# A change to a kernel

A Trainium2 kernel in raw Bass for eight cores. Each change is traced through the code before it is run; then its result is given, and at the end why.

## The inputs

From the reference program:

~~~python
kernel_name = 'mk_seq_preln_d1_jaxref_4096_e9c594'
~~~

The reference program's inputs, by name, type and shape, before any split over the cores:

~~~text
L0_attn_hidden_states: float32 [1, 8192, 4096]
L0_attn_Wq: float32 [4096, 4096]
L0_attn_Wk: float32 [4096, 1024]
L0_attn_Wv: float32 [4096, 1024]
L0_attn_Wo: float32 [4096, 4096]
L0_ffn_qw_gate: int32 [11008, 4096]
L0_ffn_qw_up: int32 [11008, 4096]
L0_ffn_qw_down: int32 [4096, 11008]
L0_ffn_s_gate: float32 [11008, 32]
L0_ffn_z_gate: float32 [11008, 32]
L0_ffn_s_up: float32 [11008, 32]
L0_ffn_z_up: float32 [11008, 32]
L0_ffn_s_down: float32 [4096, 86]
L0_ffn_z_down: float32 [4096, 86]
~~~

## The kernel

This version passes the check below. Parts that the changes do not touch are left out, as marked.

~~~python
import math
import numpy as np
import ml_dtypes
import concourse.bass as bass
import concourse.mybir as mybir
from concourse.bass_utils import run_bass_kernel_spmd
F32 = mybir.dt.float32
BF16 = mybir.dt.bfloat16
I32 = mybir.dt.int32
AF = mybir.ActivationFunctionType
ALU = mybir.AluOpType
AX = mybir.AxisListType
NCORES = 8
S = 8192
H = 4096
TOK = 1024
HALO = 512
LTOK = TOK + HALO
NHT = H // 128
NH = 32
NKV = 8
HD = 128
GQ = NH // NKV
II = 11008
NIT = II // 128
SCALE = 1.0 / math.sqrt(HD)
EPS = 1e-5
THETA = 10000.0
KB = 1024
SBUF_BASE = 16512
NEG = -1e30
NKVS = 2 * NKV
NSL = NKVS + NH + 32
NRING = NSL - 4
STEPS = [(s, c) for c in range(3) for s in range(3)]
STEPS += [(s, c) for s in range(3, NKVS) for c in range(3)]
NST = len(STEPS)
EV = [("t", t) for t in range(4)]
EV += [("s", 0), ("t", 4), ("s", 1), ("t", 5), ("s", 2), ("t", 6), ("t", 7)]
EV += [("s", 3), ("t", 8), ("s", 4), ("t", 9), ("s", 5), ("t", 10), ("t", 11)]
EV += [("s", i) for i in range(6, NST)]
NAS = NKV * 8 * GQ
FILL = [(tt, dt) for lo, hi in ((0, 16), (16, 28)) for tt in range(2) for dt in range(lo, hi)]
FILL += [(tt, dt) for tt in range(2, 8) for dt in range(28)]
NPRE = 32
PT = [32, 32, 22]
P0 = [0, 32, 64]
DCH = [[(0, 16), (16, 32)], [(0, 16), (16, 32)], [(0, 16), (16, 22)]]
DSUB = [[(0, 32)], [(0, 32)], [(0, 16), (16, 20), (20, 22)]]
CW = 16 * 128
NQ = 4
NB = 5
WHERE = []
# ... lines 54 to 56 left out
NCH = len(WHERE)
def gu_chunk(j, c):
    r = min(j // 32, 2)
    return r * NHT * 2 + j * 4 + c
def dn_chunk(m, c):
    return sum(PT[:m // NHT + 1]) * 4 + m * 2 + c
def cv(buf, a, b):
    return buf.ap().rearrange("p (k i) -> p k i", i=128)[:, a:b, :]
def pt_bank(n):
    return n % 5 % 2
def row_buf(t):
    return (t % 4, t // 4 + 1) if t < 10 else (t % 2, 4)
def row_of(t):
    return HALO + t * 128 if t < 8 else (t - 8) * 128
def first_token(c):
    return (c + 1) % 3 * 512
def fill_at(u):
    return 13 * u // 2
def k_steps(n):
    return len([1 for s, _ in STEPS[:n] if s % 2 == 0])
def v_steps(n):
    return len([1 for s, _ in STEPS[:n] if s % 2 == 1])
def build_program():
    nc = bass.Bass("TRN2", target_bir_lowering=False)
    def dram_in(name, shape, dt):
        return nc.dram_tensor(name, list(shape), dt, kind="ExternalInput").ap()
    def sb(name, shape, dtype, off):
        return nc.alloc_sbuf_tensor_at(name, shape, dtype, offset=SBUF_BASE + int(off))
    def sem(name):
        return nc.alloc_semaphore(name)
    x0s = dram_in("x0s", [LTOK, H], F32)
    w_in = dram_in("w_in", [NSL, 128, H], F32)
# ... lines 89 to 96 left out
    y_t = nc.dram_tensor("y_t", [H, TOK], F32, kind="ExternalOutput").ap()
    scr_x1 = nc.dram_tensor("scr_x1", [TOK, H], BF16, kind="Internal").ap()
    scr_xt = nc.dram_tensor("scr_xt", [NHT, 128, 4, 256], BF16, kind="Internal").ap()
    scr_y = [nc.dram_tensor(f"scr_y{r}", [H, TOK], F32, kind="Internal").ap() for r in range(2)]
    OFF_C = 0
    OFF_M = 12 * KB
    OFF_A = 13.5 * KB
    OFF_SL = 77.5 * KB
    OFF_R = 149.5 * KB
    OFF_W = 181.5 * KB
    tabk = sb("tabk", [128, 2 * LTOK], F32, OFF_C)
    tabq = sb("tabq", [128, 2 * TOK], F32, OFF_C)
    masks = sb("masks", [128, 768], BF16, OFF_C + 8 * KB)
    diag = [sb(f"diag{i}", [128, 128], BF16, OFF_C + 10 * KB + i * 256) for i in range(4)]
    bst2 = sb("bst2", [128, 8 * 48], F32, OFF_C + 10.5 * KB)
    ident = sb("ident", [128, 128], BF16, OFF_M)
    c_zero = sb("c_zero", [128, 1], F32, OFF_M + 256)
    root0 = sb("root0", [128, 1], F32, OFF_M + 1120)
    c_eps = sb("c_eps", [128, 1], F32, OFF_M + 1088)
    bst = [sb(f"bst{i}", [128, 48], F32, OFF_M + 288 + i * 192) for i in range(2)]
    mv = [sb(f"mv{i}", [128, 4], F32, OFF_M + 672 + i * 32) for i in range(2)]
    mv2 = [sb(f"mv2_{i}", [128, 4], F32, OFF_M + 736 + i * 32) for i in range(8)]
    nmx = sb("nmx", [128, 4], F32, OFF_M + 992)
    ssum = sb("ssum", [128, 4], F32, OFF_M + 1024)
    rsum = sb("rsum", [128, 4], F32, OFF_M + 1056)
    xo = sb("xo", [128, NHT * TOK], BF16, OFF_A)
    x1 = sb("x1", [128, 8 * H], BF16, OFF_A)
    x0e = [sb(f"x0e{i}", [128, 512], F32, OFF_A + i * 8 * KB + 6 * KB) for i in range(8)]
    hT = sb("hT", [128, 32 * TOK], BF16, OFF_A)
# ... lines 126 to 129 left out
    rt1k = sb("rt1k", [128, 512], F32, OFF_SL)
    rt2k = sb("rt2k", [128, 512], F32, OFF_SL + 2 * KB)
    vt = [sb(f"vt{i}", [128, 512], BF16, OFF_SL + 4 * KB + i * KB) for i in range(2)]
    xnst = [sb(f"xnst{i}", [128, H], BF16, OFF_SL + 24 * KB + i * 8 * KB) for i in range(2)]
    x0st = [sb(f"x0st{i}", [128, H], F32, OFF_SL + 40 * KB + i * 16 * KB) for i in range(2)]
    x0st += [sb(f"x0st{i + 2}", [128, H], F32, OFF_R + i * 16 * KB) for i in range(2)]
    rt2q = sb("rt2q", [128, 512], F32, OFF_SL + 70 * KB)
    x0c = [sb(f"x0c{i}", [128, 512], F32, OFF_SL + 64 * KB + i * 2 * KB) for i in range(4)]
    xh = sb("xh", [128, NHT * HALO], BF16, OFF_R)
    qT = [sb(f"qT{i}", [128, GQ * TOK], BF16, OFF_R + i * 8 * KB) for i in range(2)]
    probs = [sb(f"probs{i}", [128, 640], BF16, OFF_R + 16 * KB + i * 1280) for i in range(3)]
    pT = [sb(f"pT{i}", [128, 2560], BF16, OFF_R + 16 * KB + 3840 + i * 5 * KB) for i in range(2)]
    rt1q = sb("rt1q", [128, 512], F32, OFF_R + 16 * KB + 3840 + 10 * KB)
# ... lines 143 to 148 left out
    wb = [sb(f"wb{i}", [128, CW], BF16, o_wb[i]) for i in range(NB)]
    szd = [sb(f"szd{i}", [128, 768], F32, OFF_W + 20 * KB + i * 3 * KB) for i in range(2)]
    szg = [sb(f"szg{i}", [128, 512], F32, OFF_C + i * 2 * KB) for i in range(2)]
    yi = [sb(f"yi{i}", [128, TOK], F32, OFF_C + 4 * KB + i * 4 * KB) for i in range(2)]
# ... lines 153 to 156 left out
    yo = [sb(f"yo{i}", [128, TOK], F32, OFF_SL + 64 * KB + i * 4 * KB) for i in range(2)]
    def psum(name, shape, dtype):
        return nc.psum_tensor(name, shape, dtype)
# ... lines 160 to 181 left out
            psum("pp2", [128, TOK], F32) as a2, psum("pp3", [128, TOK], F32) as a3:
        pp = [a3, a2, a0, a1]
    i_ld = sem("i_ld")
    k_ld = sem("k_ld")
    q_ld = sem("q_ld")
    v_pre = sem("v_pre")
    x_ld = [sem(f"x_ld{i}") for i in range(4)]
    v_b = sem("v_b")
    a_sq = sem("a_sq")
    a_n = sem("a_n")
    t_t = sem("t_t")
    v_t = sem("v_t")
    a_t = sem("a_t")
    w_ld = [sem(f"w_ld{i}") for i in range(3)]
    wl_ld = [sem(f"wl_ld{i}") for i in range(4)]
# ... lines 197 to 212 left out
    t_pv = sem("t_pv")
    v_at = sem("v_at")
    x0_ld = [sem(f"x0_ld{i}") for i in range(4)]
    xe_ld = sem("xe_ld")
    t_po = sem("t_po")
    v_po = sem("v_po")
    t_wo = sem("t_wo")
    t_o = sem("t_o")
    v_o = sem("v_o")
    v_os = sem("v_os")
    x_st = sem("x_st")
    xl_st = [sem(f"xl_st{i}") for i in range(8)]
    v_s2 = sem("v_s2")
# ... lines 226 to 234 left out
    v_w = sem("v_w")
    t_w = sem("t_w")
    a_si = sem("a_si")
    v_h = sem("v_h")
    xr_ld = [sem(f"xr_ld{i}") for i in range(2)]
    v_xt = sem("v_xt")
    xt_st = [sem(f"xt_st{i}") for i in range(2)]
    yi_ld = [sem(f"yi_ld{i}") for i in range(2)]
    v_y = sem("v_y")
    y_st = [sem(f"y_st{i}") for i in range(2)]
    xo3 = xo.ap().rearrange("p (k t) -> p k t", t=TOK)
    xh3 = xh.ap().rearrange("p (k t) -> p k t", t=HALO)
    x2nT3 = x2nT.ap().rearrange("p (k t) -> p k t", t=TOK)
    attnT3 = attnT.ap().rearrange("p (h t) -> p h t", t=TOK)
    def xn_dst(t, q):
        if t >= 8:
            return xh3[:, 8 * q:8 * q + 8, (t - 8) * 128:(t - 7) * 128]
        return xo3[:, 8 * q:8 * q + 8, t * 128:(t + 1) * 128]
    def eight(buf):
        return buf.ap().rearrange("p (k t) -> p k t", t=128)
    def xn_chunk(ht, c):
        if c == 2:
            return xh[:, ht * HALO:(ht + 1) * HALO]
        return xo[:, ht * TOK + c * 512:ht * TOK + (c + 1) * 512]
    def load_gu_chunk(sync, n):
        r, _, tile, c = WHERE[n]
        j = P0[r] + tile
        if c == 0:
            sync.dma_start(szg[j % 2][:], szgu_in[j]).then_inc(sg_ld[j % 2], 16)
        sync.dma_start(qw[n % NQ][:], qgu_in[j, c // 2, :, (c % 2) * CW:(c % 2 + 1) * CW]
                       ).then_inc(qw_ld[n % NQ], 16)
    def sp_prog(sync):
        sync.dma_start(ident[:], id_in[:]).then_inc(i_ld, 16)
        for t in range(12):
            b = row_buf(t)[0]
            if t >= 4:
                sync.wait_ge(a_n, t - 3 if t < 10 else t - 1)
            sync.dma_start(x0st[b][:], x0s[row_of(t):row_of(t) + 128, :]).then_inc(x_ld[b], 16)
            if t == 4:
                sync.dma_start(tabk[:], csk_in[:]).then_inc(k_ld, 16)
        sync.wait_ge(v_k, 3 * NKV)
        sync.dma_start(tabq[:], csq_in[:]).then_inc(q_ld, 16)
        sync.dma_start(masks[:], mk_in[:]).then_inc(q_ld, 16)
        sync.wait_ge(t_q, 2 * NH)
        for tt in range(8):
            sync.dma_start(x0e[tt][:], x0s[HALO + tt * 128:HALO + (tt + 1) * 128, 0:512]
                           ).then_inc(xe_ld, 16)
        sync.wait_ge(v_at, 64)
        for i in range(4):
            sync.dma_start(x0c[i][:], x0s[HALO + i * 128:HALO + (i + 1) * 128, 512:1024]
                           ).then_inc(x0_ld[i], 16)
        for i in range(64):
            oc, tt = i // 8, i % 8
            sync.wait_ge(v_o, i + 1)
            sync.dma_start(scr_x1[tt * 128:(tt + 1) * 128, oc * 512:(oc + 1) * 512],
                           x1[:, tt * H + oc * 512:tt * H + (oc + 1) * 512]
                           ).then_inc(x_st if oc < 7 else xl_st[tt], 16)
            if 8 <= i and i + 4 < 64:
                oc, tt = (i + 4) // 8, (i + 4) % 8
                sync.dma_start(x0c[i % 4][:], x0s[HALO + tt * 128:HALO + (tt + 1) * 128,
                                                  oc * 512:(oc + 1) * 512]
                               ).then_inc(x0_ld[i % 4], 16)
            if i == 55:
                load_gu_chunk(sync, 0)
                load_gu_chunk(sync, 1)
        sync.wait_ge(t_o, 64)
        for n in range(2, NCH):
            r, down, tile, c = WHERE[n]
            if n >= NQ:
                sync.wait_ge(v_w, n - NQ + 1)
            if not down:
                j = P0[r] + tile
                if c == 0 and j >= 2:
                    sync.wait_ge(v_w, gu_chunk(j - 2, 3) + 1)
                load_gu_chunk(sync, n)
            else:
                m = r * NHT + tile
                if c == 0:
                    if m >= 2:
                        sync.wait_ge(v_w, dn_chunk(m - 2, 1) + 1)
                    wd = 256 * len(DSUB[r])
                    sync.dma_start(szd[m % 2][:, 0:wd], szd_in[r][tile]).then_inc(sd_ld[m % 2], 16)
                k0, k1 = DCH[r][c]
                sync.dma_start(qw[n % NQ][:, 0:(k1 - k0) * 128],
                               qd_in[r][tile, :, k0 * 128:k1 * 128]).then_inc(qw_ld[n % NQ], 16)
    def row_transposes(tensor, t):
        tensor.wait_ge(a_n, t + 1)
        for q in range(4):
            if t >= 1 and q == 0:
                tensor.wait_ge(v_t, t)
            elif t >= 1:
                tensor.wait_ge(a_t, 3 * (t - 1) + q)
            for i in range(8):
                ht = 8 * q + i
                mm = tensor.transpose(ptr[q][:, i * 128:(i + 1) * 128],
                                      xnst[t % 2][:, ht * 128:(ht + 1) * 128], ident[:])
            mm.then_inc(t_t, 1)
# ... lines 332 to 341 left out
        for ht in range(NHT):
# ... lines 343 to 345 left out
    def v_transposes(tensor, i):
        iv = v_steps(i)
        tensor.wait_ge(a_vt, iv + 1)
        if iv >= 1:
            tensor.wait_ge(v_v, iv)
        for b in range(4):
            mm = tensor.transpose(pvt[:, b * 128:(b + 1) * 128],
                                  vt[iv % 2][:, b * 128:(b + 1) * 128], ident[:])
        mm.then_inc(t_vt, 1)
    def q_part(tensor, e, lo, hi):
# ... lines 356 to 366 left out
        if e % 4 == 3 and hi == 8:
            mm.then_inc(t_q, 1)
    def scores(tensor, s):
        g, qt, hh = s // 32, s // 4 % 8, s % 4
# ... lines 371 to 398 left out
    def attend(tensor, idx):
        g, qt = idx // 8, idx % 8
        tensor.wait_ge(a_pe, 5 * idx + 5)
        p4 = pT[idx % 2].ap().rearrange("p (h j q) -> p h j q", h=GQ, j=5)
        for j in range(5):
            mm = tensor.matmul(pr[1][:], vB[g][:, (qt + j) * 128:(qt + j + 1) * 128], p4[:, :, j, :],
                               start=(j == 0), stop=(j == 4))
        mm.then_inc(t_pv, 1)
    def wo_part(tensor, lo, hi):
        for i in range(lo, hi):
            tt, dt = FILL[i]
            if dt == 0 and tt < 2:
                tensor.wait_ge(v_at, 48)
                tensor.wait_ge(v_rq, 3 * (2 * NH - 1 + tt))
            elif dt == 0:
                tensor.wait_ge(v_po, tt - 1)
# ... lines 415 to 418 left out
            elif tt == 0 and dt % 8 == 0:
                tensor.wait_ge(w_ld[n % 3], 16 * (n // 3 + 1))
            buf = w[n % 3] if dt < 24 else wl[0]
            mm = tensor.matmul(pq[tt % 2][:], attnT[:, dt * TOK + tt * 128:dt * TOK + (tt + 1) * 128],
                               buf[:, dt % 8 * 512:(dt % 8 + 1) * 512],
                               start=(dt == 0), stop=(dt == 27))
            if dt == 27:
                mm.then_inc(t_po, 1)
    def x1_transposes(tensor, tt):
        for q in range(4):
            tensor.wait_ge(a_n2 if q < 2 else v_n2, tt + 1)
            if tt == 7 and q >= 2:
                tensor.wait_ge(v_o, 64)
            elif tt >= 1:
                tensor.wait_ge(v_t2 if q % 2 == 0 else a_t2, 2 * (tt - 1) + q // 2 + 1)
            for i in range(8):
                ht = 8 * q + i
                mm = tensor.transpose(ptn[tt][q][:, i * 128:(i + 1) * 128],
                                      x1[:, tt * H + ht * 128:tt * H + (ht + 1) * 128], ident[:])
            mm.then_inc(t_t2, 1)
    def pe_prog(tensor):
        tensor.wait_ge(i_ld, 16)
        late = None
        for kind, i in EV:
            if kind == "t":
                row_transposes(tensor, i)
            else:
# ... lines 446 to 479 left out
        for tt in range(8):
            if tt < 2:
                tensor.wait_ge(v_po, 7 + tt)
            for dt in range(28, NHT):
                mm = tensor.matmul(po[tt][:], attnT[:, dt * TOK + tt * 128:dt * TOK + (tt + 1) * 128],
                                   wl[0][:, dt % 8 * 512:(dt % 8 + 1) * 512],
                                   start=(dt == 28), stop=(dt == NHT - 1))
            mm.then_inc(t_o, 1)
        for oc in range(1, 7):
            for kq in range(4):
                n = NKVS + NH + 4 * oc + kq
                tensor.wait_ge(w_ld[(n - 1) % 3], 16 * ((n - 1) // 3 + 1))
                for tt in range(8):
                    if kq == 0:
# ... lines 494 to 500 left out
                    if kq == 3:
                        mm.then_inc(t_o, 1)
                    elif tt == 7:
                        mm.then_inc(t_wo, 1)
        for i in range(4):
            tensor.wait_ge(wl_ld[i], 32 if i == 0 else 16)
        for tt in range(8):
            tensor.wait_ge(v_o, 48 + tt + 1 if tt < 2 else 56 + tt - 1)
            for dt in range(NHT):
                mm = tensor.matmul(po[tt % 2][:],
                                   attnT[:, dt * TOK + tt * 128:dt * TOK + (tt + 1) * 128],
                                   wl[dt // 8][:, dt % 8 * 512:(dt % 8 + 1) * 512],
                                   start=(dt == 0), stop=(dt == NHT - 1))
            mm.then_inc(t_o, 1)
            if tt >= 1:
                if tt == 1:
                    tensor.wait_ge(v_o, 54)
                x1_transposes(tensor, tt - 1)
        tensor.wait_ge(v_w, 1)
        tensor.wait_ge(v_o, 56)
        for hf in range(2):
            if hf == 1:
                x1_transposes(tensor, 7)
            tensor.wait_ge(v_t2, 8 * (hf + 1))
            tensor.wait_ge(a_t2, 8 * (hf + 1))
            for k in range(16):
                mm = tensor.matmul(pp[0][:, hf * 512:(hf + 1) * 512], wb[0][:, k * 128:(k + 1) * 128],
                                   x2nT[:, k * TOK + hf * 512:k * TOK + (hf + 1) * 512],
                                   start=(k == 0), stop=False)
        mm.then_inc(t_w, 1)
        tensor.wait_ge(v_o, 64)
        for n in range(1, NCH):
            r, down, tile, c = WHERE[n]
            tensor.wait_ge(v_w, n + 1)
            if not down:
                j = P0[r] + tile
# ... lines 537 to 539 left out
                elif c == 0 and r >= 1:
                    tensor.wait_ge(v_y, r * NHT - 2 + 2 * tile)
                for k in range(16):
                    kk = (c % 2) * 16 + k
                    for hf in range(2):
                        mm = tensor.matmul(pst[:, hf * 512:(hf + 1) * 512],
                                           wb[n % NB][:, k * 128:(k + 1) * 128],
                                           x2nT[:, kk * TOK + hf * 512:kk * TOK + (hf + 1) * 512],
                                           start=(kk == 0), stop=(kk == NHT - 1))
                mm.then_inc(t_w, 1)
            else:
                m = r * NHT + tile
                pst = pp[tile % 4]
                if c == 0 and tile >= 4:
                    tensor.wait_ge(v_y, m - 3)
                elif c == 0 and tile < 2:
                    tensor.wait_ge(v_h, P0[r] + PT[r] - 1)
                elif c == 0:
                    tensor.wait_ge(v_h, P0[r] + PT[r])
                k0, k1 = DCH[r][c]
                for k in range(k0, k1):
                    if tile == 0 and k == PT[r] - 1:
                        tensor.wait_ge(v_h, P0[r] + PT[r])
                    for hf in range(2):
                        mm = tensor.matmul(pst[:, hf * 512:(hf + 1) * 512],
                                           wb[n % NB][:, (k - k0) * 128:(k - k0 + 1) * 128],
                                           hT[:, k * TOK + hf * 512:k * TOK + (hf + 1) * 512],
                                           start=(k == 0), stop=(k == PT[r] - 1))
                mm.then_inc(t_w, 1)
    def row_stats(vector, t):
        bs, st = bst[t % 2], mv[t % 2]
        buf, n = row_buf(t)
        vector.wait_ge(x_ld[buf], 16 * n)
        if t >= 2:
            vector.wait_ge(a_n, t - 1)
        for i in range(8):
            op = vector.bn_stats(bs[:, 6 * i:6 * i + 6], x0st[buf][:, i * 512:(i + 1) * 512])
        op.then_inc(v_b, 1)
        vector.wait_ge(v_b, 4 * t + 1)
        vector.bn_aggr(st[:, 0:2], bs[:]).then_inc(v_b, 1)
    def row_scale(vector, t):
        st = mv[t % 2]
        vector.wait_ge(a_sq, t + 1)
        vector.reciprocal(st[:, 2:3], st[:, 2:3]).then_inc(v_b, 1)
        vector.wait_ge(v_b, 4 * t + 3)
        vector.tensor_scalar(st[:, 3:4], st[:, 0:1], st[:, 2:3], -1.0,
                             ALU.mult, ALU.mult).then_inc(v_b, 1)
    def row_evict(vector, t):
        vector.wait_ge(t_t, 4 * t + 1)
        vector.tensor_copy(xn_dst(t, 0), eight(ptr[0])).then_inc(v_t, 1)
    def k_evict(vector, i):
        s, c = STEPS[i]
        n = k_steps(i)
        p = pkv[i % 3]
        vector.wait_ge(t_kv, i + 1)
        vector.wait_ge(v_k, n)
        c0 = first_token(c)
        vector.tensor_tensor(rt1k[0:64, :], p[64:128, :], tabk[0:64, LTOK + c0:LTOK + c0 + 512],
                             ALU.mult).then_inc(v_rk, 1)
        vector.tensor_tensor(rt1k[64:128, :], p[0:64, :], tabk[64:128, LTOK + c0:LTOK + c0 + 512],
                             ALU.mult).then_inc(v_rk, 1)
        vector.tensor_tensor(rt2k[:, :], p[:, :], tabk[:, c0:c0 + 512], ALU.mult).then_inc(v_rk, 1)
        vector.wait_ge(v_rk, 3 * (n + 1))
        vector.tensor_tensor(kT[s // 2][:, c0:c0 + 512], rt2k[:, :], rt1k[:, :],
                             ALU.add).then_inc(v_k, 1)
    def v_evict(vector, i):
        s, c = STEPS[i]
        iv = v_steps(i)
        vector.wait_ge(t_vt, iv + 1)
        c0 = first_token(c)
        vector.tensor_copy(vB[s // 2][:, c0:c0 + 512], pvt[:, 0:512]).then_inc(v_v, 1)
    def q_rope(vector, k, part):
# ... lines 612 to 614 left out
        if part == 0:
            vector.wait_ge(t_q, k + 1)
            vector.wait_ge(v_q, k)
            vector.tensor_tensor(rt1q[0:64, :], p[64:128, :], tabq[0:64, TOK + c0:TOK + c0 + 512],
                                 ALU.mult).then_inc(v_rq, 1)
        elif part == 1:
            vector.tensor_tensor(rt1q[64:128, :], p[0:64, :], tabq[64:128, TOK + c0:TOK + c0 + 512],
                                 ALU.mult).then_inc(v_rq, 1)
        elif part == 2:
            vector.tensor_tensor(rt2q[:, :], p[:, :], tabq[:, c0:c0 + 512], ALU.mult).then_inc(v_rq, 1)
        else:
            vector.wait_ge(v_rq, 3 * (k + 1))
# ... lines 627 to 629 left out
            vector.tensor_tensor(qT[h // 4 % 2][:, col:col + 512], rt2q[:, :], rt1q[:, :],
                                 ALU.add).then_inc(v_q, 1)
    def diagonal(vector, s):
        vector.wait_ge(a_ex, s + 1)
        if s >= 4:
            vector.wait_ge(t_tb, 5 * (s - 3))
        vector.reciprocal(rsum[:, s % 4:s % 4 + 1], ssum[:, s % 4:s % 4 + 1]).then_inc(v_rc, 1)
        vector.wait_ge(v_rc, s + 1)
        vector.tensor_scalar(diag[s % 4][:], ident[:], rsum[:, s % 4:s % 4 + 1], None,
                             ALU.mult).then_inc(v_dg, 1)
    def attn_evict(vector, idx):
        g, qt = idx // 8, idx % 8
        vector.wait_ge(t_pv, idx + 1)
        vector.tensor_copy(attnT3[:, g * GQ:(g + 1) * GQ, qt * 128:(qt + 1) * 128],
                           pr[1].ap().rearrange("p (h q) -> p h q", h=GQ)).then_inc(v_at, 1)
    def wo_evict(vector, tt):
        vector.wait_ge(t_po, tt + 1)
        if tt == 0:
            vector.wait_ge(xe_ld, 128)
        vector.tensor_tensor(x0e[tt][:], pq[tt % 2][:], x0e[tt][:], ALU.add).then_inc(v_po, 1)
    def x1_evict(vector, i):
        oc, tt = i // 8, i % 8
        blk = x1[:, tt * H + oc * 512:tt * H + (oc + 1) * 512]
        vector.wait_ge(t_o, i + 1)
        if oc >= 1:
            vector.wait_ge(x0_ld[i % 4], 16 * (i // 4 - 1))
        else:
            vector.wait_ge(v_po, tt + 1)
        vector.tensor_tensor(blk, po[tt if oc < 7 else tt % 2][:],
                             x0c[i % 4][:] if oc >= 1 else x0e[tt][:], ALU.add).then_inc(v_o, 1)
        vector.wait_ge(v_o, i + 1)
        vector.bn_stats(bst2[:, tt * 48 + oc * 6:tt * 48 + oc * 6 + 6], blk).then_inc(v_os, 1)
    def x1_stats(vector, tt):
        st = mv2[tt]
        vector.wait_ge(v_os, 56 + tt + 1)
        vector.bn_aggr(st[:, 0:2], bst2[:, tt * 48:(tt + 1) * 48]).then_inc(v_s2, 1)
    def x1_norm(vector, tt):
        st = mv2[tt]
        vector.wait_ge(a_sq, 13 + tt + 1)
        vector.reciprocal(st[:, 2:3], st[:, 2:3]).then_inc(v_s2, 1)
        vector.wait_ge(v_s2, 3 * tt + 2)
        vector.tensor_scalar(st[:, 3:4], st[:, 0:1], st[:, 2:3], -1.0,
                             ALU.mult, ALU.mult).then_inc(v_s2, 1)
        vector.wait_ge(v_s2, 3 * tt + 3)
        vector.wait_ge(x_st, 56 * 16)
        vector.wait_ge(xl_st[tt], 16)
        half = x1[:, tt * H + 2048:(tt + 1) * H]
        vector.tensor_scalar(half, half, st[:, 2:3], st[:, 3:4], ALU.mult, ALU.add).then_inc(v_n2, 1)
    def x2_evict(vector, tt):
        for q in (0, 2):
            vector.wait_ge(t_t2, 4 * tt + q + 1)
            vector.tensor_copy(x2nT3[:, 8 * q:8 * q + 8, tt * 128:(tt + 1) * 128],
                               eight(ptn[tt][q])).then_inc(v_t2, 1)
    def dequantize(vector, n):
        r, down, tile, c = WHERE[n]
        if not down:
            j = P0[r] + tile
            sz = szg[j % 2]
            subs = [(0, 16, 256 * (c // 2))]
            if c == 0:
                vector.wait_ge(sg_ld[j % 2], (j // 2 + 1) * 16)
        else:
            m = r * NHT + tile
            sz = szd[m % 2]
            k0, k1 = DCH[r][c]
            subs = [(a - k0, b - k0, 256 * i) for i, (a, b) in enumerate(DSUB[r])
                    if k0 <= a and b <= k1] or [(0, k1 - k0, 0)]
            if c == 0:
                vector.wait_ge(sd_ld[m % 2], (m // 2 + 1) * 16)
        vector.wait_ge(qw_ld[n % NQ], (n // NQ + 1) * 16)
        for a, b, s0 in subs:
            z_bc = sz[:, s0 + 128:s0 + 256].unsqueeze(1).to_broadcast([128, b - a, 128])
            op = vector.tensor_tensor(cv(qf[n % NQ], a, b), cv(qw[n % NQ], a, b), z_bc,
                                      ALU.subtract)
        op.then_inc(v_z, 1)
        vector.wait_ge(v_z, n + 1)
        if n >= NB:
            vector.wait_ge(t_w, n - NB + 1)
        for a, b, s0 in subs:
            s_bc = sz[:, s0:s0 + 128].unsqueeze(1).to_broadcast([128, b - a, 128])
            op = vector.tensor_tensor(cv(wb[n % NB], a, b), cv(qf[n % NQ], a, b), s_bc,
                                      ALU.mult)
        op.then_inc(v_w, 1)
    def dve_prog(vector):
        vector.memset(c_zero[:], 0.0)
        vector.memset(c_eps[:], EPS).then_inc(v_pre, 1)
        row_stats(vector, 0)
        row_scale(vector, 0)
        late = []
        for kind, i in EV:
            if kind == "t":
                if i + 1 < 12 and i % 4 != 3:
                    row_stats(vector, i + 1)
                    row_scale(vector, i + 1)
                row_evict(vector, i)
                if i + 1 < 12 and i % 4 == 3:
                    row_stats(vector, i + 1)
                    row_scale(vector, i + 1)
            for j in late:
                if STEPS[j][0] % 2 == 0:
                    if j == 0:
                        vector.wait_ge(k_ld, 16)
                    k_evict(vector, j)
            if kind == "s" and i >= 2 and STEPS[i - 2][0] % 2 == 1:
# ... lines 734 to 754 left out
            u = NPRE + s - 8 * NH
            if u >= 1:
                for i in range(fill_at(u - 1), fill_at(u)):
                    if FILL[i][1] == 27:
                        wo_evict(vector, FILL[i][0])
        diagonal(vector, NAS - 1)
        wo_evict(vector, 7)
        attn_evict(vector, NAS // 4 - 1)
        for i in range(56):
            x1_evict(vector, i)
        for tt in range(8):
            if tt == 4:
                dequantize(vector, 0)
            x1_evict(vector, 56 + tt)
            x1_stats(vector, tt)
            if tt >= 1:
                x2_evict(vector, tt - 1)
            x1_norm(vector, tt)
        x2_evict(vector, 7)
        vector.wait_ge(t_o, 64)
        for n in range(1, NCH + NB):
            if n >= NB:
                r, down, tile, c = WHERE[n - NB]
                if not down and c == 3:
                    j = P0[r] + tile
                    vector.wait_ge(a_si, j + 1)
                    vector.wait_ge(t_w, n - NB + 1)
                    vector.tensor_tensor(hT[:, tile * TOK:(tile + 1) * TOK], sil[j % 2][:],
                                         pp[2 * (tile % 2) + 1][:], ALU.mult).then_inc(v_h, 1)
                    if r == 0:
                        vector.wait_ge(xr_ld[j % 2], (j // 2 + 1) * 16)
# ... lines 786 to 790 left out
                if down and c == 1:
                    m = r * NHT + tile
                    vector.wait_ge(yi_ld[m % 2], (m // 2 + 1) * 16)
                    if m >= 2:
                        vector.wait_ge(y_st[m % 2], (m // 2) * 16)
                    if tile < 2:
                        vector.wait_ge(v_h, P0[r] + PT[r])
                    vector.wait_ge(t_w, n - NB + 1)
                    if r == 0:
                        vector.tensor_tensor(
                            yo[m % 2].ap().rearrange("p (t a i) -> p t a i", a=4, i=32),
                            pp[tile % 4].ap().rearrange("p (t a i) -> p t a i", a=4, i=32),
                            yib[m % 2].ap().rearrange("p (a t i) -> p t a i", a=4, i=32),
                            ALU.add).then_inc(v_y, 1)
                    else:
                        vector.tensor_tensor(yo[m % 2][:], pp[tile % 4][:], yi[m % 2][:],
                                             ALU.add).then_inc(v_y, 1)
            if n < NCH:
                dequantize(vector, n)
    def row_root(scalar, t):
        st = mv[t % 2]
        scalar.wait_ge(v_b, 4 * t + 2)
        scalar.activation(st[:, 2:3], st[:, 1:2], AF.Sqrt, bias=c_eps[:]).then_inc(a_sq, 1)
    def row_normalize(scalar, t):
        st = mv[t % 2]
        scalar.wait_ge(v_b, 4 * t + 4)
        if t >= 2:
            scalar.wait_ge(t_t, 4 * (t - 1))
        scalar.activation(xnst[t % 2][:], x0st[row_buf(t)[0]][:], AF.Identity, bias=st[:, 3:4],
                          scale=st[:, 2:3]).then_inc(a_n, 1)
    def xt_load(scalar, m):
        scalar.dma_start(xr[m % 2].ap().rearrange("p (t h) -> p t h", h=128),
                         scr_x1.rearrange("(t p) h -> p t h", p=128)[:, :, m * 128:(m + 1) * 128]
                         ).then_inc(xr_ld[m % 2], 16)
    def xt_store(scalar, m):
        scalar.wait_ge(v_xt, m + 1)
        for a in range(4):
            scalar.dma_start(scr_xt[m, :, a, :].rearrange("(b h) x -> h b x", b=4),
                             xq[m % 2][a * 32:(a + 1) * 32, :].rearrange("h (b x) -> h b x", b=4)
                             ).then_inc(xt_st[m % 2], 16)
    def act_prog(scalar):
        scalar.wait_ge(v_pre, 1)
        row_root(scalar, 0)
        row_normalize(scalar, 0)
        late = None
        for kind, i in EV:
            if kind == "t":
                if i + 1 < 12 and i % 4 != 3:
                    row_root(scalar, i + 1)
                    row_normalize(scalar, i + 1)
                for q in (1, 2, 3):
                    scalar.wait_ge(t_t, 4 * i + q + 1)
                    scalar.activation(xn_dst(i, q), eight(ptr[q]), AF.Copy).then_inc(a_t, 1)
                if i + 1 < 12 and i % 4 == 3:
                    row_root(scalar, i + 1)
                    row_normalize(scalar, i + 1)
            if late is not None:
                iv = v_steps(late)
                scalar.wait_ge(t_kv, late + 1)
                if iv >= 2:
                    scalar.wait_ge(t_vt, iv - 1)
# ... lines 852 to 876 left out
        scalar.wait_ge(v_at, 64)
        scalar.activation(root0[:], c_zero[:], AF.Sqrt, bias=c_eps[:]).then_inc(a_sq, 1)
        scalar.wait_ge(x_st, 56 * 16)
        for tt in range(9):
            if tt < 8:
                scalar.wait_ge(v_s2, 3 * tt + 1)
                scalar.activation(mv2[tt][:, 2:3], mv2[tt][:, 1:2], AF.Sqrt,
                                  bias=c_eps[:]).then_inc(a_sq, 1)
            if tt >= 1:
                for q in (1, 3):
# ... lines 887 to 897 left out
        for r in range(3):
            for tile in range(PT[r]):
                j = P0[r] + tile
                scalar.wait_ge(t_w, gu_chunk(j, 1) + 1)
                if j >= 2:
                    scalar.wait_ge(v_h, j - 1)
                if r >= 1 and tile < 2:
                    scalar.wait_ge(y_st[j % 2], (r * NHT // 2) * 16)
                scalar.activation(sil[j % 2][:], pp[2 * (tile % 2)][:], AF.Silu,
                                  bias=c_zero[:]).then_inc(a_si, 1)
                if r == 0 and tile >= 1:
                    xt_store(scalar, tile - 1)
# ... lines 910 to 915 left out
            for tile in range(NHT + 2):
                m = r * NHT + tile
                if tile < NHT:
                    if m >= 2:
                        scalar.wait_ge(v_y, m - 1)
                    if r == 0:
                        scalar.dma_start(yib[m % 2][:], scr_xt[m].rearrange("p a x -> p (a x)")
                                         ).then_inc(yi_ld[m % 2], 16)
                    else:
                        scalar.wait_ge(y_st[m % 2], ((m - NHT) // 2 + 1) * 16)
                        scalar.dma_start(yi[m % 2][:], scr_y[r - 1][tile * 128:(tile + 1) * 128, :]
                                         ).then_inc(yi_ld[m % 2], 16)
                if tile >= 2:
                    scalar.wait_ge(v_y, m - 1)
                    dst = scr_y[r] if r < 2 else y_t
                    scalar.dma_start(dst[(tile - 2) * 128:(tile - 1) * 128, :],
                                     yo[m % 2][:]).then_inc(y_st[m % 2], 16)
        for i in range(2):
            scalar.wait_ge(y_st[i], 3 * NHT // 2 * 16)
    def pool_prog(gpsimd):
        gpsimd.wait_ge(a_n, 1)
        for n in range(NSL):
            m = n - 3
            if n >= NRING:
                if n == NRING:
                    gpsimd.wait_ge(v_at, 64)
                    gpsimd.wait_ge(t_o, 8)
                gpsimd.dma_start(wl[n - NRING][:], w_in[n]).then_inc(wl_ld[n - NRING], 16)
                continue
            if n == NKVS + NH + 3:
                gpsimd.wait_ge(t_s, 32 * (NKV - 1))
                gpsimd.dma_start(wl[0][:], w_in[n]).then_inc(wl_ld[0], 16)
                continue
            slot = n if n < NKVS + NH + 3 else n - 1
            if m >= NKVS + NH + 4:
                oc, kq = (m - NKVS - NH) // 4, (m - NKVS - NH) % 4
                if kq < 3:
                    gpsimd.wait_ge(t_wo, 3 * oc + kq - 2)
                else:
                    gpsimd.wait_ge(t_o, 8 * oc + 8)
            elif m >= NKVS + NH:
                gpsimd.wait_ge(t_po, 8)
            elif m >= NKVS:
                gpsimd.wait_ge(t_q, 2 * (m - NKVS) + 2)
            elif m >= 0:
                gpsimd.wait_ge(t_kv, STEPS.index((m, 2)) + 1)
            gpsimd.dma_start(w[slot % 3][:], w_in[n]).then_inc(w_ld[slot % 3], 16)
    with nc.Block() as block:
        block.sync(sp_prog)
        block.tensor(pe_prog)
        block.vector(dve_prog)
# ... lines 967 to 970 left out
_CACHE = {}
def _host_inputs(inputs):
# ... lines 973 to 978 left out
    wo = np.ascontiguousarray(np.asarray(inputs["L0_attn_Wo"], dtype=np.float32)[:, ph])
    def cols(w):
        return w.reshape(NHT, 128, -1, 128).transpose(2, 1, 0, 3).reshape(-1, 128, H)
    wo_s = wo.reshape(4, 8, 128, 8, 512).transpose(3, 0, 2, 1, 4).reshape(32, 128, H)
    w_in = np.empty((NSL, 128, H), dtype=np.float32)
# ... lines 984 to 994 left out
    def gu(q):
        q = np.asarray(q, dtype=np.int32)[idx.reshape(-1)].reshape(NIT, 128, 128, NHT)
        return q.transpose(0, 2, 3, 1).reshape(NIT, 128, NHT * 128)
    def gu_s(s):
        s = np.asarray(s, dtype=np.float32)[idx.reshape(-1)].reshape(NIT, 128, 32)
        return np.repeat(s.transpose(0, 2, 1), 4, axis=1)
# ... lines 1001 to 1021 left out
        lo = c * TOK - HALO
# ... lines 1023 to 1045 left out
def kernel(**inputs):
    if "nc" not in _CACHE:
        _CACHE["nc"] = build_program()
    nc = _CACHE["nc"]
    in_maps = _host_inputs(inputs)
    res = run_bass_kernel_spmd(nc, in_maps, core_ids=list(range(NCORES)))
    parts = [np.asarray(res.results[c]["y_t"], dtype=np.float32).reshape(32, 128, TOK)
             .transpose(2, 1, 0).reshape(TOK, H) for c in range(NCORES)]
    return np.concatenate(parts, axis=0).reshape(1, S, H)
~~~

## The check

Each version is built for the chip and then run in the instruction-level simulator with its race detector on. The run must end, and the outputs must be finite and agree with the reference within bounds. A version can fail by a data race, a semaphore race, a deadlock, NaN or inf, wrong values, a read of memory that it has not written, or a refusal by the build. The simulator fills memory that was never written with NaN and refuses most reads of bytes that still belong to an earlier tile.

## Change 1, to the kernel above

~~~diff
--- before.py
+++ after.py
@@ -41,7 +41,8 @@
 EV += [("s", i) for i in range(6, NST)]
 NAS = NKV * 8 * GQ
 FILL = [(tt, dt) for lo, hi in ((0, 16), (16, 28)) for tt in range(2) for dt in range(lo, hi)]
-FILL += [(tt, dt) for tt in range(2, 8) for dt in range(28)]
+FILL += [(tt, dt) for tt in range(2, 6) for dt in range(28)]
+FILL += [(tt, dt) for lo, hi in ((0, 8), (8, 28)) for tt in (6, 7) for dt in range(lo, hi)]
 NPRE = 32
 PT = [32, 32, 22]
 P0 = [0, 32, 64]
@@ -64,8 +65,7 @@
     return buf.ap().rearrange("p (k i) -> p k i", i=128)[:, a:b, :]
 def pt_bank(n):
     return n % 5 % 2
-def row_buf(t):
-    return (t % 4, t // 4 + 1) if t < 10 else (t % 2, 4)
+ROW_BUF = [(0, 1), (1, 1), (4, 1), (5, 1), (2, 1), (3, 1), (0, 2), (1, 2), (2, 2), (3, 2), (0, 3), (1, 3)]
 def row_of(t):
     return HALO + t * 128 if t < 8 else (t - 8) * 128
 def first_token(c):
@@ -112,6 +112,7 @@
     ident = sb("ident", [128, 128], BF16, OFF_M)
     c_zero = sb("c_zero", [128, 1], F32, OFF_M + 256)
     root0 = sb("root0", [128, 1], F32, OFF_M + 1120)
+    c_mh = sb("c_mh", [128, 1], F32, OFF_M + 1152)
     c_eps = sb("c_eps", [128, 1], F32, OFF_M + 1088)
     bst = [sb(f"bst{i}", [128, 48], F32, OFF_M + 288 + i * 192) for i in range(2)]
     mv = [sb(f"mv{i}", [128, 4], F32, OFF_M + 672 + i * 32) for i in range(2)]
@@ -133,6 +134,7 @@
     xnst = [sb(f"xnst{i}", [128, H], BF16, OFF_SL + 24 * KB + i * 8 * KB) for i in range(2)]
     x0st = [sb(f"x0st{i}", [128, H], F32, OFF_SL + 40 * KB + i * 16 * KB) for i in range(2)]
     x0st += [sb(f"x0st{i + 2}", [128, H], F32, OFF_R + i * 16 * KB) for i in range(2)]
+    x0st += [sb(f"x0st{i + 4}", [128, H], F32, OFF_A + 32 * KB + i * 16 * KB) for i in range(2)]
     rt2q = sb("rt2q", [128, 512], F32, OFF_SL + 70 * KB)
     x0c = [sb(f"x0c{i}", [128, 512], F32, OFF_SL + 64 * KB + i * 2 * KB) for i in range(4)]
     xh = sb("xh", [128, NHT * HALO], BF16, OFF_R)
@@ -185,8 +187,10 @@
     k_ld = sem("k_ld")
     q_ld = sem("q_ld")
     v_pre = sem("v_pre")
-    x_ld = [sem(f"x_ld{i}") for i in range(4)]
+    x_ld = [sem(f"x_ld{i}") for i in range(6)]
+    x0_pc = sem("x0_pc")
     v_b = sem("v_b")
+    g_b = sem("g_b")
     a_sq = sem("a_sq")
     a_n = sem("a_n")
     t_t = sem("t_t")
@@ -216,6 +220,7 @@
     xe_ld = sem("xe_ld")
     t_po = sem("t_po")
     v_po = sem("v_po")
+    t_wf = sem("t_wf")
     t_wo = sem("t_wo")
     t_o = sem("t_o")
     v_o = sem("v_o")
@@ -242,20 +247,20 @@
     yi_ld = [sem(f"yi_ld{i}") for i in range(2)]
     v_y = sem("v_y")
     y_st = [sem(f"y_st{i}") for i in range(2)]
-    xo3 = xo.ap().rearrange("p (k t) -> p k t", t=TOK)
+    xo4 = xo.ap().rearrange("p (c k t) -> p c k t", c=2, t=512)
     xh3 = xh.ap().rearrange("p (k t) -> p k t", t=HALO)
     x2nT3 = x2nT.ap().rearrange("p (k t) -> p k t", t=TOK)
     attnT3 = attnT.ap().rearrange("p (h t) -> p h t", t=TOK)
     def xn_dst(t, q):
         if t >= 8:
             return xh3[:, 8 * q:8 * q + 8, (t - 8) * 128:(t - 7) * 128]
-        return xo3[:, 8 * q:8 * q + 8, t * 128:(t + 1) * 128]
+        return xo4[:, t // 4, 8 * q:8 * q + 8, t % 4 * 128:(t % 4 + 1) * 128]
     def eight(buf):
         return buf.ap().rearrange("p (k t) -> p k t", t=128)
     def xn_chunk(ht, c):
         if c == 2:
             return xh[:, ht * HALO:(ht + 1) * HALO]
-        return xo[:, ht * TOK + c * 512:ht * TOK + (c + 1) * 512]
+        return xo[:, (c * NHT + ht) * 512:(c * NHT + ht + 1) * 512]
     def load_gu_chunk(sync, n):
         r, _, tile, c = WHERE[n]
         j = P0[r] + tile
@@ -266,9 +271,15 @@
     def sp_prog(sync):
         sync.dma_start(ident[:], id_in[:]).then_inc(i_ld, 16)
         for t in range(12):
-            b = row_buf(t)[0]
-            if t >= 4:
-                sync.wait_ge(a_n, t - 3 if t < 10 else t - 1)
+            b = ROW_BUF[t][0]
+            if t >= 6:
+                sync.wait_ge(a_n, t - 5 if t < 8 else t - 3)
+            if t == 0:
+                sync.dma_start(x0st[b][:, 0:2048], x0s[row_of(t):row_of(t) + 128, 0:2048]
+                               ).then_inc(x0_pc, 16)
+                sync.dma_start(x0st[b][:, 2048:H], x0s[row_of(t):row_of(t) + 128, 2048:H]
+                               ).then_inc(x_ld[b], 16)
+                continue
             sync.dma_start(x0st[b][:], x0s[row_of(t):row_of(t) + 128, :]).then_inc(x_ld[b], 16)
             if t == 4:
                 sync.dma_start(tabk[:], csk_in[:]).then_inc(k_ld, 16)
@@ -424,6 +435,8 @@
                                start=(dt == 0), stop=(dt == 27))
             if dt == 27:
                 mm.then_inc(t_po, 1)
+            elif tt == 7 and dt == 7:
+                mm.then_inc(t_wf, 1)
     def x1_transposes(tensor, tt):
         for q in range(4):
             tensor.wait_ge(a_n2 if q < 2 else v_n2, tt + 1)
@@ -436,6 +449,15 @@
                 mm = tensor.transpose(ptn[tt][q][:, i * 128:(i + 1) * 128],
                                       x1[:, tt * H + ht * 128:tt * H + (ht + 1) * 128], ident[:])
             mm.then_inc(t_t2, 1)
+    def last_tile(tensor, pst):
+        for hf in range(2):
+            for k in range(PT[2]):
+                n = NCH - 2 + k // 16
+                mm = tensor.matmul(pst[:, hf * 512:(hf + 1) * 512],
+                                   wb[n % NB][:, k % 16 * 128:(k % 16 + 1) * 128],
+                                   hT[:, k * TOK + hf * 512:k * TOK + (hf + 1) * 512],
+                                   start=(k == 0), stop=(k == PT[2] - 1))
+            mm.then_inc(t_w, 1)
     def pe_prog(tensor):
         tensor.wait_ge(i_ld, 16)
         late = None
@@ -557,6 +579,10 @@
                 elif c == 0:
                     tensor.wait_ge(v_h, P0[r] + PT[r])
                 k0, k1 = DCH[r][c]
+                if n == NCH - 2:
+                    tensor.wait_ge(v_w, NCH)
+                    last_tile(tensor, pst)
+                    break
                 for k in range(k0, k1):
                     if tile == 0 and k == PT[r] - 1:
                         tensor.wait_ge(v_h, P0[r] + PT[r])
@@ -568,24 +594,24 @@
                 mm.then_inc(t_w, 1)
     def row_stats(vector, t):
         bs, st = bst[t % 2], mv[t % 2]
-        buf, n = row_buf(t)
-        vector.wait_ge(x_ld[buf], 16 * n)
+        buf, n = ROW_BUF[t]
+        if t == 0:
+            vector.wait_ge(x0_pc, 16)
+        else:
+            vector.wait_ge(x_ld[buf], 16 * n)
         if t >= 2:
             vector.wait_ge(a_n, t - 1)
         for i in range(8):
+            if t == 0 and i == 4:
+                vector.wait_ge(x_ld[buf], 16 * n)
             op = vector.bn_stats(bs[:, 6 * i:6 * i + 6], x0st[buf][:, i * 512:(i + 1) * 512])
         op.then_inc(v_b, 1)
-        vector.wait_ge(v_b, 4 * t + 1)
+        vector.wait_ge(v_b, 2 * t + 1)
         vector.bn_aggr(st[:, 0:2], bs[:]).then_inc(v_b, 1)
-    def row_scale(vector, t):
-        st = mv[t % 2]
-        vector.wait_ge(a_sq, t + 1)
-        vector.reciprocal(st[:, 2:3], st[:, 2:3]).then_inc(v_b, 1)
-        vector.wait_ge(v_b, 4 * t + 3)
-        vector.tensor_scalar(st[:, 3:4], st[:, 0:1], st[:, 2:3], -1.0,
-                             ALU.mult, ALU.mult).then_inc(v_b, 1)
     def row_evict(vector, t):
         vector.wait_ge(t_t, 4 * t + 1)
+        if t == 8:
+            vector.wait_ge(a_n, 10)
         vector.tensor_copy(xn_dst(t, 0), eight(ptr[0])).then_inc(v_t, 1)
     def k_evict(vector, i):
         s, c = STEPS[i]
@@ -665,7 +691,7 @@
         vector.bn_aggr(st[:, 0:2], bst2[:, tt * 48:(tt + 1) * 48]).then_inc(v_s2, 1)
     def x1_norm(vector, tt):
         st = mv2[tt]
-        vector.wait_ge(a_sq, 13 + tt + 1)
+        vector.wait_ge(a_sq, 1 + tt + 1)
         vector.reciprocal(st[:, 2:3], st[:, 2:3]).then_inc(v_s2, 1)
         vector.wait_ge(v_s2, 3 * tt + 2)
         vector.tensor_scalar(st[:, 3:4], st[:, 0:1], st[:, 2:3], -1.0,
@@ -712,19 +738,17 @@
         op.then_inc(v_w, 1)
     def dve_prog(vector):
         vector.memset(c_zero[:], 0.0)
+        vector.memset(c_mh[:], -0.5)
         vector.memset(c_eps[:], EPS).then_inc(v_pre, 1)
         row_stats(vector, 0)
-        row_scale(vector, 0)
         late = []
         for kind, i in EV:
             if kind == "t":
                 if i + 1 < 12 and i % 4 != 3:
                     row_stats(vector, i + 1)
-                    row_scale(vector, i + 1)
                 row_evict(vector, i)
                 if i + 1 < 12 and i % 4 == 3:
                     row_stats(vector, i + 1)
-                    row_scale(vector, i + 1)
             for j in late:
                 if STEPS[j][0] % 2 == 0:
                     if j == 0:
@@ -773,7 +797,17 @@
         x2_evict(vector, 7)
         vector.wait_ge(t_o, 64)
         for n in range(1, NCH + NB):
-            if n >= NB:
+            if n >= NCH + NB - 2:
+                hf = n - (NCH + NB - 2)
+                m = 3 * NHT - 1
+                cols = slice(hf * 512, (hf + 1) * 512)
+                if hf == 0:
+                    vector.wait_ge(yi_ld[m % 2], (m // 2 + 1) * 16)
+                    vector.wait_ge(y_st[m % 2], (m // 2) * 16)
+                vector.wait_ge(t_w, NCH - 1 + hf)
+                vector.tensor_tensor(yo[m % 2][:, cols], pp[(NHT - 1) % 4][:, cols],
+                                     yi[m % 2][:, cols], ALU.add).then_inc(v_y, 1)
+            elif n >= NB:
                 r, down, tile, c = WHERE[n - NB]
                 if not down and c == 3:
                     j = P0[r] + tile
@@ -807,16 +841,12 @@
                                              ALU.add).then_inc(v_y, 1)
             if n < NCH:
                 dequantize(vector, n)
-    def row_root(scalar, t):
-        st = mv[t % 2]
-        scalar.wait_ge(v_b, 4 * t + 2)
-        scalar.activation(st[:, 2:3], st[:, 1:2], AF.Sqrt, bias=c_eps[:]).then_inc(a_sq, 1)
     def row_normalize(scalar, t):
         st = mv[t % 2]
-        scalar.wait_ge(v_b, 4 * t + 4)
+        scalar.wait_ge(g_b, 3 * t + 3)
         if t >= 2:
             scalar.wait_ge(t_t, 4 * (t - 1))
-        scalar.activation(xnst[t % 2][:], x0st[row_buf(t)[0]][:], AF.Identity, bias=st[:, 3:4],
+        scalar.activation(xnst[t % 2][:], x0st[ROW_BUF[t][0]][:], AF.Identity, bias=st[:, 3:4],
                           scale=st[:, 2:3]).then_inc(a_n, 1)
     def xt_load(scalar, m):
         scalar.dma_start(xr[m % 2].ap().rearrange("p (t h) -> p t h", h=128),
@@ -830,19 +860,18 @@
                              ).then_inc(xt_st[m % 2], 16)
     def act_prog(scalar):
         scalar.wait_ge(v_pre, 1)
-        row_root(scalar, 0)
         row_normalize(scalar, 0)
         late = None
         for kind, i in EV:
             if kind == "t":
                 if i + 1 < 12 and i % 4 != 3:
-                    row_root(scalar, i + 1)
                     row_normalize(scalar, i + 1)
+                if i == 8:
+                    scalar.wait_ge(a_n, 10)
                 for q in (1, 2, 3):
                     scalar.wait_ge(t_t, 4 * i + q + 1)
                     scalar.activation(xn_dst(i, q), eight(ptr[q]), AF.Copy).then_inc(a_t, 1)
                 if i + 1 < 12 and i % 4 == 3:
-                    row_root(scalar, i + 1)
                     row_normalize(scalar, i + 1)
             if late is not None:
                 iv = v_steps(late)
@@ -925,16 +954,37 @@
                         scalar.wait_ge(y_st[m % 2], ((m - NHT) // 2 + 1) * 16)
                         scalar.dma_start(yi[m % 2][:], scr_y[r - 1][tile * 128:(tile + 1) * 128, :]
                                          ).then_inc(yi_ld[m % 2], 16)
-                if tile >= 2:
+                if m == 3 * NHT + 1:
+                    for hf in range(2):
+                        cols = slice(hf * 512, (hf + 1) * 512)
+                        scalar.wait_ge(v_y, 3 * NHT + hf)
+                        scalar.dma_start(y_t[(NHT - 1) * 128:NHT * 128, cols],
+                                         yo[m % 2][:, cols]).then_inc(y_st[m % 2], 16)
+                elif tile >= 2:
                     scalar.wait_ge(v_y, m - 1)
                     dst = scr_y[r] if r < 2 else y_t
                     scalar.dma_start(dst[(tile - 2) * 128:(tile - 1) * 128, :],
                                      yo[m % 2][:]).then_inc(y_st[m % 2], 16)
         for i in range(2):
-            scalar.wait_ge(y_st[i], 3 * NHT // 2 * 16)
+            scalar.wait_ge(y_st[i], (3 * NHT // 2 + i) * 16)
+    def row_scale(gpsimd, t):
+        st = mv[t % 2]
+        gpsimd.wait_ge(v_b, 2 * t + 2)
+        gpsimd.tensor_tensor(st[:, 1:2], st[:, 1:2], c_eps[:], ALU.add).then_inc(g_b, 1)
+        gpsimd.wait_ge(g_b, 3 * t + 1)
+        gpsimd.tensor_tensor(st[:, 2:3], st[:, 1:2], c_mh[:], ALU.pow).then_inc(g_b, 1)
+        gpsimd.wait_ge(g_b, 3 * t + 2)
+        gpsimd.tensor_scalar(st[:, 3:4], st[:, 0:1], st[:, 2:3], -1.0,
+                             ALU.mult, ALU.mult).then_inc(g_b, 1)
     def pool_prog(gpsimd):
-        gpsimd.wait_ge(a_n, 1)
-        for n in range(NSL):
+        gpsimd.wait_ge(v_pre, 1)
+        for t in range(12):
+            row_scale(gpsimd, t)
+            if t in (1, 2, 4):
+                n = t // 2 if t > 1 else 0
+                gpsimd.wait_ge(a_n, t)
+                gpsimd.dma_start(w[n][:], w_in[n]).then_inc(w_ld[n], 16)
+        for n in range(3, NSL):
             m = n - 3
             if n >= NRING:
                 if n == NRING:
@@ -953,11 +1003,13 @@
                     gpsimd.wait_ge(t_wo, 3 * oc + kq - 2)
                 else:
                     gpsimd.wait_ge(t_o, 8 * oc + 8)
+            elif n == NKVS + NH + 4:
+                gpsimd.wait_ge(t_wf, 1)
             elif m >= NKVS + NH:
                 gpsimd.wait_ge(t_po, 8)
             elif m >= NKVS:
                 gpsimd.wait_ge(t_q, 2 * (m - NKVS) + 2)
-            elif m >= 0:
+            else:
                 gpsimd.wait_ge(t_kv, STEPS.index((m, 2)) + 1)
             gpsimd.dma_start(w[slot % 3][:], w_in[n]).then_inc(w_ld[slot % 3], 16)
     with nc.Block() as block:
~~~

### Trace

1. Hunks in order.
- `FILL`: tiles 6 and 7 are interleaved as (6,0..7), (7,0..7), (6,8..27), (7,8..27); indices 168..223, banks `pq[0]` and `pq[1]`.
- `ROW_BUF` replaces `row_buf`; `x0st4/5` at OFF_A+32 KB and +48 KB; `c_mh` at OFF_M+1152; `x_ld` grows to six; `x0_pc`, `g_b`, `t_wf` are new.
- `xo` is relaid as (c k t), in `xn_dst` and `xn_chunk`.
- SP: row 0 is loaded in two pieces, with new `a_n` waits.
- PE: `t_wf` on (7,7); `last_tile` for the final down tile.
- DVE: `row_scale` is removed, `v_b` is two per row, `a_n >= 10` at row 8, `a_sq` is rebased, and the final evict is split by half.
- ACT: `row_root` is removed, `g_b` wait, `a_n >= 10` at row 8, split final store.
- Pool: `row_scale` with three `g_b` per row, early weight loads, `t_wf` for n=52.

2. Does any row buffer get reloaded too soon? Row 6 reuses buffer 0 (row 0) and waits `a_n >= 1`; row 7 follows row 1 and waits 2; row 8 follows row 4 in buffer 2 and waits 5; row 9 waits 6; row 10 follows row 6 and waits 7; row 11 waits 8. Each number is exactly the previous tenant's normalize. Buffer 0 loads give `x_ld[0]` 16, 32, 48, matching counts 1, 2, 3.

3. Do the moved buffers collide with `xo` and `xh`? `xo` is 64 KB; its c=1 half starts at 32*512*2 = 32 KB, under `x0st4/5`. The first write there is row 4's eviction, after `t_t` 17, and row 4's transposes wait `a_n >= 5`, so rows 2 and 3 have been read. Rows 8 and 9 sit at OFF_R, under `xh` (32 KB). The eviction of row 8 is held on DVE and ACT by `wait_ge(a_n, 10)`. DVE issues `row_stats(9)` before that wait and ACT issues `row_normalize(9)` before it, so the wait can be met.

4. The statistics. For row 0, `bn_stats` i=0..3 covers columns 0..2047 after `x0_pc`; i=4 waits `x_ld[0]`. `v_b` reaches 2t+1, then 2t+2; Pool waits 2t+2. Pool's three operations are chained by `g_b` 3t+1 and 3t+2, as dependent SBUF reads require, and ACT waits 3t+3. `mv[t%2]` is rewritten only after `a_n >= t-1`, which is row t-2's normalize. Pool writes `st[:, 1:2]` after `bn_aggr`, with the same ordering. The operands are [128,1] fp32 in SBUF, so GpSimd touches no PSUM; whether it takes `ALU.pow` the Trainium skill does not say. `c_mh` occupies 1152..1155, clear of `root0` at 1120, inside the 1536-byte region, and is written before `v_pre`.

5. Can Pool stall on weights? At t=1 it waits `a_n >= 1` and loads w[0]; at t=2, `a_n >= 2`, w[1]; at t=4, `a_n >= 4`, w[2]. All these rows were already scaled. Steps 0..8 use only weights 0..2, and row 11's statistics come at event t10, before step 9 needs weight 3. No cycle here. `a_sq` is now 1 for `root0`, then `1 + tt + 1`; the printed increments agree.

6. Final tile. `last_tile` runs hf 0 and 1 after `v_w >= NCH`, adding two to `t_w`: NCH-1 and NCH. The break skips the old n=NCH-1. DVE waits `NCH - 1 + hf`, and each half is its own 2 KiB bank. `v_y` goes 96, 97; ACT waits 96, 97 with m=97, `yo[1]`. `y_st[1]` ends at 49*16, and the last wait is `(48 + i) * 16`. This closes.

7. The `t_wf` path. n=52 has slot 51, so w[0]. It previously waited `t_po >= 8`. The last use of dt 0..7 is now (7,7), whose completion raises `t_wf`; PE matmuls complete in order, so (6,0..7) is finished as well. Tile 7's start waits `v_po >= 6`, so `pq[1]` is free of tile 5.

8. Who evicts tile 6? DVE's in-loop rule is `for i in range(fill_at(u - 1), fill_at(u))` with `if FILL[i][1] == 27`. Before the change, tile 6's dt 27 was at 56 + 5*28 - 1 = 195. Now it is at 168 + 16 + 20 - 1 = 203. Tile 7's end stays at 223.
- u = 32 + s - 256. At s=255, u=31 and the range is fill_at(30)=195 to fill_at(31)=201. The old 195 is in the range; 203 is not.
- At s=256, u=32 and the range would be 201..207, which includes 203.

9. How far does s go? The loop header is among the left-out lines of `dve_prog`. What is printed: there are `NAS` = 8*8*4 = 256 scores, s = 0..255; right after the loop comes `diagonal(vector, NAS - 1)`, which fits a loop over the scores with the diagonal one behind, ending at s=255. The rule also lags by one (`u - 1` to `u`, guarded by `u >= 1`), which fits PE filling `fill_at(u)..fill_at(u+1)` at the same s. On that reading DVE covers indices below 201, and the tail after the loop holds only `wo_evict(vector, 7)`. In the old order only tile 7's end lay in 201..223, which is why one explicit call was enough; now two ends lie there.

10. The consequence. `wo_evict(6)` is never issued. `wo_evict(7)` waits `t_po >= 8`, which PE can still give, and brings `v_po` to 7 only. PE's tt=0 of the output tail waits `v_po >= 7` and goes through; tt=1 waits `7 + tt` = 8 and never does. DVE takes `x1_evict(0)`, then blocks at `x1_evict(1)` on `t_o >= 2`. No other printed line increments `v_po`. SP, ACT and Pool then wait on `v_o`, `x_st` and `t_o` for ever.

11. Weighing. Row staging, Pool scaling and the split final tile all close on printed waits. The `FILL` reorder moves an eviction index from 195 to 203, past the end of the DVE range that the printed tail implies. If the hidden loop ran to s=256 the eviction would still happen; the printed epilogue points against that. Other uses of `xo` in the unseen part of `q_part` cannot be judged. The forecast is a hang at PE's wait for `v_po` 8.

Verdict before the run: it deadlocks (chance of passing: 27 in 100).

### Result

The version deadlocked.

~~~text
DeadlockException: Deadlock detected!
simulate(): machine quiescent with 5 timeline(s) still parked — deadlock:
  Core 0: PE is stuck at I-10285 (EventSemaphore, just before kernel.py:506): v_po (Sem149) is 7 and must be >= 8. Everything found on this core that adds to it has run; DVE I-32560 (TensorTensor, kernel.py:675) is the last in program order.
  Core 0: SP is stuck at I-205 (EventSemaphore, just before kernel.py:300): v_o (Sem153) is 1 and must be >= 2. DVE I-32570 (TensorTensor, kernel.py:684) would add 1, but comes 2 instructions after I-32568, where DVE is stuck; 62 more instructions would add to it.
  Core 0: DVE is stuck at I-32568 (EventSemaphore, just before kernel.py:684): t_o (Sem152) is 1 and must be >= 2. PE I-10289 (Matmult, kernel.py:506) would add 1, but comes 4 instructions after I-10285, where PE is stuck; 62 more instructions would add to it.
  Core 0: ACT is stuck at I-38808 (EventSemaphore, just before kernel.py:912): x_st (Sem155) is 16 and must be >= 896. SP I-206 (DMACopy, kernel.py:300) would add 16, but comes 1 instruction after I-205, where SP is stuck; 54 more instructions would add to it.
  Core 0: PL is stuck at I-39970 (EventSemaphore, just before kernel.py:1014): t_wo (Sem151) is 0 and must be >= 1. PE I-10386 (Matmult, kernel.py:519) would add 1, but comes 101 instructions after I-10285, where PE is stuck; 17 more instructions would add to it.
~~~

## Trying a fix

Steps 8 to 10 found this fault: PE needs `v_po` 8, has 7, and every DVE increment has run. The reordered `FILL` line lost tile 6's eviction. The epilogue, before `wo_evict(vector, 7)`, is the repair point because it preserves `t_wf` and keeps the evictions in order.

~~~diff
--- before.py
+++ after.py
@@ -783,4 +783,5 @@
                         wo_evict(vector, FILL[i][0])
         diagonal(vector, NAS - 1)
+        wo_evict(vector, 6)
         wo_evict(vector, 7)
         attn_evict(vector, NAS // 4 - 1)
~~~

The added call waits for `t_po` 7, which precedes the 8 that DVE already reached, so it adds no cycle. It fills `x0e[6]`, frees `pq[0]` and brings `v_po` to 8 after tile 7. The counts of the split final tile close at `t_w` NCH, `v_y` 97 and `y_st[1]` 49*16. The remaining risk is a later race or value fault that the deadlock hid, including one in left-out lines. Chance of passing: 88 in 100.

The patched version passed the check.

The run confirms that the patched version finishes with right values in the simulator; it was not run on a chip. The patch cures the fault, since tile 6's sum now reaches `x0e[6]`, and it keeps the whole change. Tile 6 is evicted after the last `diagonal`, not inside the score loop. By the indices, a tail loop over `FILL` entries from `fill_at(NPRE - 1)` on, in place of the two calls, would do as well; it was not run. The other hunks were not tested singly.

## Why change 1 failed

Each end marker in `FILL` has to lie in a range that DVE scans, or have a call of its own after the loop. The rule comes from the code. Before the change, tile 6's marker lay inside the last scanned range and only tile 7's lay beyond it, so one explicit call was enough. A chip would hang as well, since a semaphore wait that nothing can satisfy never ends (not run).

The trace in hindsight. The forecast was right, by the real cause. Steps 8 to 10 decided it.

Step 10 is inexact in one detail: "SP, ACT and Pool then wait on `v_o`, `x_st` and `t_o`". Pool waits on `t_wo`: for m = 52, oc is 1 and kq is 0, so the code takes `3 * oc + kq - 2` = 1. The other two are as stated.

Step 9 rested on the left-out loop header; the final value of `v_po` settles it. The passing run also settles, for builder and simulator, step 4's doubt about `ALU.pow` on GpSimd. The use of `xo` in left-out lines, raised in step 11, raised no fault there either.

To carry over. When a work list is reordered and another engine consumes it by index ranges with an explicit call after its loop, recompute each end marker's index and compare it with the last range, counting increments against the largest wait.
